# Re-timing the third token chunk's routing one-hots in the tail loops, with two buffers for the split routing weights and tile-plan scratch moved into shared scratch

A Trainium2 kernel in raw Bass, reviewed for correctness before it was run.

## The reference

~~~python
import numpy as np
import jax
import jax.numpy as jnp
def _softmax(x, axis=-1):
    return jax.nn.softmax(x, axis=axis)
def _gelu(x):
    return jax.nn.gelu(x, approximate=True)
def _silu(x):
    return jax.nn.silu(x)
def _sigmoid(x):
    return jax.nn.sigmoid(x)
def _layernorm(x, axis=-1, eps=1e-05):
    m = jnp.mean(x, axis=axis, keepdims=True)
    v = jnp.var(x, axis=axis, keepdims=True)
    return (x - m) / jnp.sqrt(v + eps)
def _scatter_add(tgt, idx, src, axis=0):
    return tgt.at[idx].add(src)
def _segment_sum(src, seg, n):
    return jax.ops.segment_sum(src, seg, n)
kernel_name = 'mk_adj_ffn_d1_adj_r2_484092'
def setup_inputs(seed: int=0):
    np.random.seed(seed)
    _w = jnp.asarray
    def _rec_inputs():
        import jax
        import jax.numpy as jnp
        _gk = jax.random.key(seed)
        x = -8.776e-05 + 1 * jax.random.normal(jax.random.fold_in(_gk, 1), (2048, 256), jnp.float32)
        _a = jax.random.bernoulli(jax.random.fold_in(_gk, 2), 0.0078125, (2048, 2048))
        _a = jnp.logical_or(_a, jnp.swapaxes(_a, -1, -2))
        _a = jnp.logical_or(_a, jnp.eye(2048, dtype=bool))
        _af = _a.astype(jnp.float32)
        _af = _af * jax.random.uniform(jax.random.fold_in(_gk, 3), (2048, 2048), jnp.float32, 0.05, 1)
        adj = _af
        return (x, adj)
    x, adj = _rec_inputs()
    def _L0_gnn_setup():
        import jax, jax.numpy as jnp
        import numpy as np
        N, NFEAT, NHID = (5000, 256, 256)
        key = jax.random.key(seed)
        ks = jax.random.split(key, 8)
        x = jax.random.normal(ks[0], (N, NFEAT), dtype=jnp.float32)
        adj = jax.random.uniform(ks[1], (N, N), dtype=jnp.float32)
        s = 1.0 / np.sqrt(NFEAT)
        W1 = jax.random.uniform(ks[2], (NFEAT, NHID), jnp.float32, -s, s)
        b1 = jax.random.uniform(ks[3], (NHID,), jnp.float32, -s, s)
        sh = 1.0 / np.sqrt(NHID)
        W3 = jax.random.uniform(ks[4], (NHID, NHID), jnp.float32, -sh, sh)
        b3 = jax.random.uniform(ks[5], (NHID,), jnp.float32, -sh, sh)
        Wf = jax.random.uniform(ks[6], (NHID, NHID), jnp.float32, -sh, sh)
        bf = jax.random.uniform(ks[7], (NHID,), jnp.float32, -sh, sh)
        return {'x': x, 'adj': adj, 'W1': W1, 'b1': b1, 'W3': W3, 'b3': b3, 'Wf': Wf, 'bf': bf}
    _L0_gnn_all = _L0_gnn_setup()
    _L0_gnn_in = {k: v for k, v in _L0_gnn_all.items() if k in ('W1', 'b1', 'W3', 'b3', 'Wf', 'bf')}
    del _L0_gnn_all
    def _L0_ffn_setup():
        import jax, jax.numpy as jnp
        import numpy as np
        D = 256
        H = 1024
        E = 8
        TOPK = 2
        key = jax.random.key(seed)
        ks = jax.random.split(key, 5)
        s = 0.02
        x = jax.random.normal(ks[0], (4, 4096, D), dtype=jnp.float32)
        gate_w = jax.random.normal(ks[1], (D, E), dtype=jnp.float32) * s
        W1 = jax.random.normal(ks[2], (E, D, H), dtype=jnp.float32) * s
        W3 = jax.random.normal(ks[3], (E, D, H), dtype=jnp.float32) * s
        W2 = jax.random.normal(ks[4], (E, H, D), dtype=jnp.float32) * s
        return {'x': x, 'gate_w': gate_w, 'W1': W1, 'W2': W2, 'W3': W3}
    _L0_ffn_all = _L0_ffn_setup()
    _L0_ffn_in = {k: v for k, v in _L0_ffn_all.items() if k in ('gate_w', 'W1', 'W2', 'W3')}
    del _L0_ffn_all
    return {'x': x, 'adj': adj, 'L0_gnn_W1': _L0_gnn_in['W1'], 'L0_gnn_b1': _L0_gnn_in['b1'], 'L0_gnn_W3': _L0_gnn_in['W3'], 'L0_gnn_b3': _L0_gnn_in['b3'], 'L0_gnn_Wf': _L0_gnn_in['Wf'], 'L0_gnn_bf': _L0_gnn_in['bf'], 'L0_ffn_gate_w': _L0_ffn_in['gate_w'], 'L0_ffn_W1': _L0_ffn_in['W1'], 'L0_ffn_W2': _L0_ffn_in['W2'], 'L0_ffn_W3': _L0_ffn_in['W3']}
def reference(x, adj, L0_gnn_W1, L0_gnn_b1, L0_gnn_W3, L0_gnn_b3, L0_gnn_Wf, L0_gnn_bf, L0_ffn_gate_w, L0_ffn_W1, L0_ffn_W2, L0_ffn_W3):
    import jax
    import jax.numpy as jnp
    def _L0_gnn_ref(x, adj, W1, b1, W3, b3, Wf, bf):
        import jax, jax.numpy as jnp
        import numpy as np
        N, NFEAT, NHID = (5000, 256, 256)
        h = jax.nn.relu(adj @ (x @ W1) + b1)
        h = jax.nn.relu(adj @ (h @ W3) + b3)
        return jnp.tanh(h @ Wf + bf)
    def _L0_ffn_ref(x, gate_w, W1, W2, W3):
        import jax, jax.numpy as jnp
        import numpy as np
        D = 256
        H = 1024
        E = 8
        TOPK = 2
        B, S, _ = x.shape
        xt = x.reshape(-1, D)
        T = xt.shape[0]
        gate_logits = xt @ gate_w
        w, idx = jax.lax.top_k(gate_logits, TOPK)
        w = jax.nn.softmax(w, axis=1).astype(xt.dtype)
        comb = jnp.zeros((T, E), dtype=xt.dtype).at[jnp.arange(T)[:, None], idx].add(w)
        out = jnp.zeros_like(xt)
        for e in range(E):
            h = jax.nn.silu(xt @ W1[e]) * (xt @ W3[e])
            out = out + h @ W2[e] * comb[:, e:e + 1]
        return out.reshape(B, S, D)
    x = x + _L0_gnn_ref(_layernorm(x, axis=-1), adj, L0_gnn_W1, L0_gnn_b1, L0_gnn_W3, L0_gnn_b3, L0_gnn_Wf, L0_gnn_bf)
    x = x + _L0_ffn_ref(_layernorm(x, axis=-1)[None], L0_ffn_gate_w, L0_ffn_W1, L0_ffn_W2, L0_ffn_W3)[0]
    return x
_drawn_inputs = setup_inputs
def setup_inputs(seed=0):
    import zlib
    import numpy as np
    out = dict(_drawn_inputs(seed))
    spreads = {}
    factors = {'L0_gnn_b1': 2.864,
     'L0_gnn_b3': 8.0,
     'L0_gnn_bf': 5.287,
     'L0_ffn_gate_w': 3.53,
     'L0_ffn_W1': 3.215,
     'L0_ffn_W2': 3.12,
     'L0_ffn_W3': 3.107}
    for name, (base, spread) in spreads.items():
        noise = np.random.default_rng([zlib.crc32(name.encode()), seed]).standard_normal(out[name].shape)
        drawn = base * np.exp(spread * noise) if base else spread * noise
        out[name] = jnp.asarray(drawn.astype(out[name].dtype))
    for name, factor in factors.items():
        out[name] = (out[name] * factor).astype(out[name].dtype)
    return out
~~~

## The kernel before

This version passed the check below.

Parts that the change does not touch are left out, as marked.

~~~python
import concourse.bass as bass
from concourse import mybir
from concourse.alu_op_type import AluOpType as ALU
from contextlib import ExitStack
F32 = mybir.dt.float32
F32R = mybir.dt.float32r
BF16 = mybir.dt.bfloat16
I32 = mybir.dt.int32
U32 = mybir.dt.uint32
ACT = mybir.ActivationFunctionType
AX = mybir.AxisListType
def gnn_and_routed_ffn(nc, x, adj, W1, b1, W3, b3, Wf, bf, gate_w, EW1, EW2, EW3, out):
    P = nc.NUM_PARTITIONS
    N, D = x.shape
    E, _, H = EW1.shape
    KD = D // P
    KH = H // P
    NT = N // P
    CT = 4
    NC = NT // CT
    CW = CT * P
    TOPK = 2
    TILES = (TOPK * N + E * (P - 1)) // P
    EPS = 1e-5
    HW = 512
    RING = 3
    YR = 3
    TURN = 6
    assert TILES % YR == 0 and (TILES - 3) % TURN == 0 and NT * E == P and KD == 2
    table = nc.dram_tensor("ffn_in_rows", (N + P, D), F32).ap()
    ctx = ExitStack()
    with ctx:
        def sem(name):
            return ctx.enter_context(nc.semaphore(name))
        KB = 1024
        arena = ctx.enter_context(nc.sbuf_tensor("arena", [P, 202 * KB // 4], F32))
# ... lines 37 to 41 left out
        Z = at("Z", [P, 2, NT, D], F32R, 128)
# ... lines 43 to 63 left out
        EWS = 12 * H
# ... lines 65 to 72 left out
        def sb(name, shape, dt):
            return ctx.enter_context(nc.sbuf_tensor(name, shape, dt))
        ident = sb("ident", [P, P], F32)
        iota = sb("iota", [P, P], F32)
        tri = sb("tri", [P, P], BF16)
        ones_b = sb("ones_b", [P, P], BF16)
        bf_parts = sb("bf_parts", [2, D], F32R)
        one_rows = sb("one_rows", [2, P], F32R)
        gw = sb("gw", [P, KD, E], F32)
        bT = sb("bT", [P, 2, KD], F32)
        m_run = sb("m_run", [P, CT + 1, E], F32)
        pcol = sb("pcol", [P, 1], F32)
        idx = sb("idx", [P, TILES], I32)
        wt = sb("wt", [P, TILES], F32)
        idx_st = sb("idx_st", [P, YR, 1], I32)
        used = [0]
        def cut(*shape):
# ... lines 90 to 93 left out
            used[0] += n
            if len(shape) == 1:
                return v
            names = " ".join("abcd"[:len(shape)])
            return v.rearrange(f"p ({names}) -> p {names}", **dict(zip("abcd", shape)))
        stats = sb("stats", [P, CT, 6], F32)
        mv = sb("mv", [P, CT, 2], F32)
        std = sb("std", [P, CT], F32)
        rstd = sb("rstd", [P, CT], F32)
        m8 = cut(CT, E)
        ix8 = cut(CT, E).bitcast(U32)
        oh = cut(2, CT, E)
        ohpos = cut(2, CT, E)
        idxf = cut(2, CT)
        dlt = cut(CT)
        ex = cut(CT)
        wk = cut(2, CT)
        gsl = cut(2 * CT).bitcast(I32)
        qi = cut(2 * CT).bitcast(I32)
        si = cut(2 * CT).bitcast(I32)
        qf = cut(2 * CT)
        sf = cut(2 * CT)
        posk = cut(2, CT)
        cnt = cut(E)
        cnt_i = cut(E).bitcast(I32)
        tl = cut(2, E)
        end = cut(E)
        sq = cut(2)
        vcol = sb("vcol", [P, NT], F32)
        eq_q = sb("eq_q", [P, E], F32)
        kq = sb("kq", [P, 1], F32)
        bf_sign = sb("bf_sign", [2, 1], F32)
        m_bf = sb("m_bf", [P, 3, CT * E], BF16)
        whi = sb("whi", [P, 2, 2 * CT], F32R)
        info = at("info", [P, 2, P], F32, 184)
        sel = at("sel", [P, P], F32, 185)
        tmp_j = at("tmp_j", [P, 8 * P], F32, 186)
        oh_q2 = at("oh_q2", [P, 2, P], F32R, 190)
        oh_s2 = at("oh_s2", [P, 2, 3 * P], F32R, 191)
        oh_m2 = at("oh_m2", [P, 2, P], F32, 194)
        te_i = sb("te_i", [1, TILES + 2], I32)
        te_f = sb("te_f", [1, 4, TILES + 1], F32)
        bank = [ctx.enter_context(nc.psum_tensor(f"bank{i}", [P, HW], F32)) for i in range(8)]
        acc = [[bank[0], bank[1]], [bank[2], bank[3]]]
        tp = [bank[4], bank[5]]
        sm = [bank[6], bank[7]]
        x_p = [bank[2], bank[3]]
        info_p = bank[5]
        gate_p = bank[4][:, 0:CT * E]
        pos_p = bank[4][:, CT * E:2 * CT * E]
        cnt_p = bank[0][:, 0:E]
        sel_p = bank[1][:, 0:TILES]
        wt_p = bank[2][:, 0:TILES]
        def token_bank(c, i):
            return (sm + acc[c % 2])[i]
        def oh_slot(c, n):
            m = 2 * CT * c + n
            four = c >= NC - 2
            used = m - 1 if not four or (c == NC - 2 and n < 2) else m - 3
            q, mask, s3 = (oh_q, oh_m, oh_s) if not four or n % 4 < 2 else (oh_q2, oh_m2, oh_s2)
            return q[:, n % 2, :], mask[:, n % 2, :], s3[:, n % 2, :], used
        up_p = bank[0:4]
        heT_p = bank[4:6]
        y_p = bank[6]
        xe_p = bank[7]
        s_const = sem("s_const")
        s_zero = sem("s_zero")
        s_x = [sem(f"s_x_in{g}") for g in range(NC)]
        s_w1 = sem("s_W1_in")
        s_w = sem("s_weights_in")
        s_adj = [sem("s_adj_even"), sem("s_adj_odd")]
        s_pool = sem("s_pool_own")
        s_alone = sem("s_alone")
        s_dve = sem("s_dve_own")
        s_sqrt = sem("s_sqrt")
# ... lines 169 to 197 left out
        s_dlt = sem("s_gap")
        s_idxf = sem("s_choices")
        s_exp = sem("s_exp")
        s_m = sem("s_chosen")
        s_pos = sem("s_pos_psum")
        s_oh = sem("s_onehots")
        s_mask = sem("s_slot_mask")
        s_ohw = sem("s_weighted_onehots")
        s_inf = sem("s_info_mm")
        s_qs = sem("s_slot_of_choice")
        s_te = sem("s_tile_experts")
        s_whi = sem("s_expert_w_hi")
        s_cnt = sem("s_counts_psum")
        s_sel = sem("s_select")
        s_selp = sem("s_slots_psum")
        s_slots = sem("s_slots")
        s_raw = [sem(f"s_raw{i}") for i in range(3)]
        s_ew = sem("s_expert_w")
        s_xg = [sem(f"s_xg{i}") for i in range(YR)]
        s_xs = sem("s_xs")
        s_xep = sem("s_xe_psum")
        s_xehi = sem("s_xe_hi")
        s_xelo = sem("s_xe_lo")
        s_ab = sem("s_up_psum")
        s_sil = sem("s_silu")
        s_he = sem("s_he")
        s_hep = sem("s_heT_psum")
        s_hehi = sem("s_heT_hi")
        s_helo = sem("s_heT_lo")
        s_yp = sem("s_y_psum")
        s_y = sem("s_y")
        s_sc = sem("s_y_added")
        SLOTS = [NT + (10 if c == NC - 2 else 2) for c in range(NC)]
        HOT = [[NT + k for k in ((10, 10, 11, 11, 12, 12, 13, 13) if c == NC - 2 else (3, 4, 6, 7, 9, 10, 12, 13))]
               for c in range(NC)]
        STEPS = HOT[-1][-1] + 2
        S1 = NC * NT
        block = ctx.enter_context(nc.Block())
        def static(v):
            return isinstance(v, int)
        def expert_load(sp, e, n):
            w = (EW1, EW3, EW2)[n]
            k = (KD, KD, KH)[n]
            one = w[bass.ds(e, 1), :, :].rearrange("o (k p) d -> p (o k) d", k=k)
            sp.dma_start(w_raw[:, n, :].rearrange("p (k d) -> p k d", k=k), one).then_inc(s_raw[n], 16)
        def ew_part(buf, n, lo):
            o = buf * EWS
            if n == 2:
                return ew[:, o + 8 * H + 2 * H * lo:o + 8 * H + 2 * H * (lo + 1)]
            v = ew[:, o + 4 * H * lo:o + 4 * H * (lo + 1)].rearrange("p (k d) -> p k d", k=KD)
            return v[:, :, n * H:(n + 1) * H]
        def raw_part(n):
            raw = w_raw[:, n, :]
            return raw if n == 2 else raw.rearrange("p (k d) -> p k d", k=KD)
        def plan_of(engine, j):
            v = engine.value_load(te_i[0:1, bass.ds(j, 1)], min_val=0, max_val=12 * E * E - 1)
            return v % E, v // E % E, v // (E * E) % 4, v // (4 * E * E)
        def refill(engine, plan, n, third):
            e, _, _, fill = plan
            for buf in range(2):
                with engine.If(fill == buf + 1):
                    third(e + 1, buf, n)
        @block.sync
        def _(sp):
            xv = x.rearrange("(t p) d -> p t d", p=P)
            adj_rows = adj.rearrange("(t p) n -> t p n", p=P)
            def x_load(g):
# ... lines 265 to 313 left out
        def _(pool):
# ... lines 315 to 319 left out
            settle(nc.gpsimd.memset(ident[:, :], 0.0))
            nc.gpsimd.affine_select(out=ident[:, :], in_=ident[:, :], compare_op=ALU.not_equal, fill=1.0, base=0,
                                    pattern=[[-1, P]], channel_multiplier=1).then_inc(s_const, 1)
            nc.gpsimd.memset(zero_rows[:, :], 0.0).then_inc(s_const, 1)
            settle(nc.gpsimd.memset(ones_b[:, :], 1.0))
            settle(nc.gpsimd.affine_select(out=tri[:, :], in_=ones_b[:, :], compare_op=ALU.is_gt, fill=0.0, base=0,
                                           pattern=[[1, P]], channel_multiplier=-1))
            nc.gpsimd.iota(iota[:, :], pattern=[[1, P]], base=0, channel_multiplier=0,
# ... lines 328 to 333 left out
            settle(nc.gpsimd.memset(eq_q[:, :], 1.0))
            settle(nc.gpsimd.affine_select(out=eq_q[:, :], in_=eq_q[:, :], compare_op=ALU.is_ge, fill=0.0, base=0,
                                           pattern=[[-NT, E]], channel_multiplier=1))
            settle(nc.gpsimd.affine_select(out=eq_q[:, :], in_=eq_q[:, :], compare_op=ALU.is_ge, fill=0.0,
                                           base=NT - 1, pattern=[[NT, E]], channel_multiplier=-1)
                   )
# ... lines 340 to 396 left out
        def _(act):
# ... lines 398 to 409 left out
            def hi_of_block(s):
# ... lines 411 to 415 left out
                if layer == 0:
# ... lines 417 to 419 left out
                    nc.scalar.copy(blk, src).then_inc(s_adjT, 1)
                else:
                    nc.scalar.copy(dst, blk).then_inc(s_hi, 1)
            def hidden1(c, f):
                act.wait_ge(s_mm, NT * (c + 1))
                if c == 0:
                    act.wait_ge(s_zero, 32)
                    act.wait_ge(s_bf, 1)
                else:
                    act.wait_ge(s_z2p, CT * c)
                for out_f in (hTs[:, 0, f, :], hTf[:, 1, f, :]):
                    last = nc.scalar.activation(out_f, acc[c % 2][f][:, :], ACT.Relu, bias=bT[:, 0, f:f + 1])
                last.then_inc(s_h1, 1)
            def hidden2(c):
                act.wait_ge(s_mm, S1 + NT * (c + 1))
                if c >= 2:
                    act.wait_ge(s_up, CT * (c - 1))
                else:
                    act.wait_ge(s_z2p, NT)
                for f in range(KD):
                    last = nc.scalar.activation(hT[:, c % 2, f, :], acc[c % 2][f][:, :], ACT.Relu,
                                                bias=bT[:, 1, f:f + 1])
                last.then_inc(s_h2, 1)
            def z_hi(t):
                act.wait_ge(s_z2, t + 1)
                act.wait_ge(s_mm, S1 - NT + t + 1)
                nc.scalar.copy(Z[:, 0, t, :], z2[:, t, :]).then_inc(s_zhi, 1)
            def token_work(c, k):
                if k in (3, 4):
                    for i in (2 * k - 6, 2 * k - 5):
                        act.wait_ge(s_up, CT * c + i + 1)
                        if c >= 1:
                            act.wait_ge(s_x1st, 16 * c)
                        nc.scalar.activation(x1[:, i, :], token_bank(c, i)[:, 0:D], ACT.Tanh).then_inc(s_th, 1)
                if k == 7:
                    roots(NC + c + 1)
                if k in (10, 11):
                    for i in (2 * k - 20, 2 * k - 19):
                        act.wait_ge(s_xtp, NT + CT * c + i + 1)
                        nc.scalar.copy(xT[:, i, :, :],
                                       token_bank(c, i)[:, 0:D].rearrange("p (k n) -> p k n", k=KD)).then_inc(s_xt, 1)
                if k == NT:
                    act.wait_ge(s_dlt, c + 1)
                    nc.scalar.activation(ex[:, :], dlt[:, :], ACT.Exp).then_inc(s_exp, 1)
                for n in range(2 * CT):
                    if k == HOT[c][n] + 1:
                        _, mask, s3, _ = oh_slot(c, n)
                        act.wait_ge(s_mask, 2 * CT * c + n + 1)
                        for a in range(2):
                            last = nc.scalar.activation(s3[:, (a + 1) * P:(a + 2) * P], mask, ACT.Copy, scale=whi[:, a, n:n + 1].bitcast(F32))
                        last.then_inc(s_ohw, 1)
            roots(1)
            x_T(0)
            x_T(1)
            z1_hi(0)
            for s in range(2 * S1):
                layer, c, jb = s // S1, s % S1 // NT, s % NT
                if s == S1:
                    act.wait_ge(s_adjT, S1)
                hi_of_block(s)
                if s < NT - CT and s % CT == 1:
                    roots(2 + s // CT)
                if s == CT:
                    act.wait_ge(s_const, 2)
                    for rows in (table, out):
                        act.dma_start(rows[N:N + P, :], zero_rows[:, :]).then_inc(s_zero, 16)
                if s < NT - 1:
                    if s < NT - 2:
                        x_T(s + 2)
                    z1_hi(s + 1)
                if NT <= s < S1 + NT and jb in (1, 2):
                    hidden1(s // NT - 1, jb - 1)
                if jb == 1 and s > S1 + NT:
                    hidden2(c - 1)
                if layer == 0 and c == NC - 1 and 2 <= jb < NT - CT + 2:
                    z_hi(jb - 2)
                if layer == 1 and c == 0 and 7 <= jb < 7 + CT:
                    z_hi(NT - CT + jb - 7)
                if layer == 1 and c >= 2:
                    token_work(c - 2, NT + jb)
                if layer == 1 and c >= 1:
                    token_work(c - 1, jb)
            hidden2(NC - 1)
            for k in range(NT):
                token_work(NC - 2, NT + k)
                token_work(NC - 1, k)
            for k in range(NT, STEPS):
                token_work(NC - 1, k)
            act.wait_ge(s_exp, NC)
            nc.scalar.activation(dlt[:, :], ex[:, :], ACT.Silu).then_inc(s_alone, 1)
            def xe_hi(j):
                act.wait_ge(s_xep, j + 1)
                if not (static(j) and j == 0):
                    act.wait_ge(s_ab, 2 * j)
                nc.scalar.copy(xeT[:, 0, :, :], xe_p[:, 0:D].rearrange("p (k n) -> p k n", k=KD)).then_inc(s_xehi, 1)
            def y_out(j, u):
                act.wait_ge(s_yp, j + 1)
                if not static(j) or j >= YR:
                    act.wait_ge(s_sc, 16 * (j - YR + 1))
                nc.scalar.copy(idx_st[:, u, :], idx[:, bass.ds(j, 1)])
                nc.scalar.activation(y_st[:, u, :], y_p[:, 0:D], ACT.Copy,
                                     scale=wt[:, bass.ds(j, 1)]).then_inc(s_y, 1)
            def third_hi(e, buf, n):
                act.wait_ge(s_raw[n], 16 * (e + 1))
                nc.scalar.copy(ew_part(buf, n, 0), raw_part(n)).then_inc(s_whi, 1)
            def tile(j, u, plan=None):
                for h in range(2):
                    if plan:
                        refill(nc.scalar, plan, h, third_hi)
                    act.wait_ge(s_ab, 2 * j + h + 1)
                    if not (static(j) and j == 0):
                        act.wait_ge(s_he, 2 * j + h - 1)
                    nc.scalar.activation(sil[:, h, :], up_p[h][:, :], ACT.Silu).then_inc(s_sil, 1)
                if not (static(j) and j == TILES - 1):
                    xe_hi(j + 1)
                if not (static(j) and j == 0):
                    y_out(j - 1, (u - 1) % YR)
                for h in range(2):
                    act.wait_ge(s_hep, 2 * j + h + 1)
                    nc.scalar.copy(heT[:, 0, CT * h:CT * (h + 1), :],
# ... lines 540 to 561 left out
        def _(dve):
# ... lines 563 to 600 left out
            def lo_of_block(s):
                layer, c, jb = s // S1, s % S1 // NT, s % NT
                if layer == 0:
                    dve.wait_ge(s_adjT, s + 1)
                else:
                    dve.wait_ge(s_hi, s + 1)
                hi = ring[:, s % RING, 0, :].bitcast(F32).rearrange("p (i n) -> p i n", i=CT)
# ... lines 608 to 628 left out
            def tile_counts(n):
                tq = tmp_j[:, 0:2 * E].rearrange("p (a e) -> p a e", a=2)
                if n == 0:
                    dve.wait_ge(s_cnt, 1)
# ... lines 633 to 663 left out
            def one_hot(c, n):
                m = 2 * CT * c + n
                t = CT * c + n % CT
                if n == 0:
                    dve.wait_ge(s_qs, c + 1)
                q, mask, s3, mapped = oh_slot(c, n)
                if c == NC - 2 and n in (2, 3):
                    dve.wait_ge(s_mm, 2 * S1)
                elif mapped > 0:
                    dve.wait_ge(s_inf, mapped)
                nc.vector.tensor_scalar(q, iota[:, :], qf[:, n:n + 1], None, ALU.is_equal)
                nc.vector.tensor_scalar(mask, iota[:, :], sf[:, n:n + 1], None, ALU.is_equal).then_inc(s_mask, 1)
                nc.vector.tensor_scalar(s3[:, 0:P], iota[:, :], sf[:, n:n + 1], vcol[:, t:t + 1],
                                        ALU.is_equal, ALU.mult).then_inc(s_oh, 1)
                if c == NC - 1:
                    tile_counts(n)
            def token_work(c, k):
# ... lines 681 to 709 left out
                    dve.wait_ge(s_idxf, c + 1)
                    io = iota[:, 0:E].unsqueeze(1).to_broadcast([P, 2 * CT, E])
                    ohv = oh[:, :, :, :].rearrange("p k i e -> p (k i) e")
                    settle(nc.vector.tensor_tensor(ohv, io, bc(idxf.rearrange("p k i -> p (k i)"), E), ALU.is_equal))
                    if c >= 1:
                        settle(nc.vector.tensor_copy(m_run[:, 0, :], m_run[:, CT, :]))
                    mb = m_bf[:, 0, :].rearrange("p (i e) -> p i e", e=E)
                    settle(nc.vector.tensor_tensor(mb, oh[:, 0, :, :], oh[:, 1, :, :], ALU.add))
                    for i in range(CT):
                        settle(nc.vector.tensor_tensor(m_run[:, i + 1, :], m_run[:, i, :], mb[:, i, :], ALU.add))
                    nc.vector.tensor_copy(m_bf[:, 2, 0:E], m_run[:, CT, :])
                    nc.vector.tensor_copy(m_bf[:, 1, :].rearrange("p (i e) -> p i e", e=E),
                                          m_run[:, 0:CT, :]).then_inc(s_m, 1)
                if k == SLOTS[c]:
                    dve.wait_ge(s_pos, c + 1)
                    for k2 in range(2):
                        last = nc.vector.tensor_tensor(ohpos[:, k2, :, :], oh[:, k2, :, :],
                                                       pos_p.rearrange("p (i e) -> p i e", e=E), ALU.mult)
                    settle(last)
                    settle(nc.vector.tensor_reduce(posk[:, :, :], ohpos[:, :, :, :], AX.X, ALU.add))
                    dve.wait_ge(s_exp, c + 1)
                    nc.vector.tensor_scalar(wk[:, 1, :], ex[:, :], 1.0, None, ALU.add)
                    settle(nc.vector.scalar_tensor_tensor(
                        out=gsl[:, :], in0=idxf.rearrange("p k i -> p (k i)"), scalar=float(N),
                        in1=posk.rearrange("p k i -> p (k i)"), op0=ALU.mult, op1=ALU.add))
                    shift = P.bit_length() - 1
                    nc.vector.reciprocal(wk[:, 0, :], wk[:, 1, :])
                    nc.vector.tensor_scalar(qi[:, :], gsl[:, :], shift, None, ALU.logical_shift_right)
                    settle(nc.vector.tensor_scalar(si[:, :], gsl[:, :], P - 1, None, ALU.bitwise_and))
                    nc.vector.tensor_tensor(wk[:, 1, :], ex[:, :], wk[:, 0, :], ALU.mult)
                    nc.vector.tensor_copy(qf[:, :], qi[:, :])
                    settle(nc.vector.tensor_copy(sf[:, :], si[:, :]))
                    wkf = wk.rearrange("p k i -> p (k i)")
                    settle(nc.vector.tensor_copy(whi[:, 0, :], wkf))
                    nc.vector.tensor_tensor(whi[:, 1, :], wkf, whi[:, 0, :].bitcast(F32),
                                            ALU.subtract).then_inc(s_qs, 1)
                for n in range(2 * CT):
                    if k == HOT[c][n]:
                        one_hot(c, n)
            def split_bf():
                dve.wait_ge(s_w, 7 * 16)
                sign = bf_sign[:, :]
                nc.vector.tensor_scalar(one_rows[:, :], iota[0:2, :], 0.0, 1.0, ALU.mult, ALU.add)
                nc.vector.tensor_scalar(sign, pcol[0:2, :], -2.0, 1.0, ALU.mult, ALU.add)
                settle(nc.vector.tensor_copy(bf_hi[:, :], bf_in[:, :]))
                settle(nc.vector.tensor_scalar(bf_hi[:, :], bf_hi[:, :].bitcast(F32), sign, None, ALU.mult))
                nc.vector.scalar_tensor_tensor(out=bf_parts[:, :], in0=bf_in[:, :], scalar=pcol[0:2, :],
                                               in1=bf_hi[:, :].bitcast(F32), op0=ALU.mult, op1=ALU.add).then_inc(s_bf, 1)
            dve.wait_ge(s_const, 3)
            for part in range(3):
                x_norm(0, part)
                if part == 0:
                    dve.wait_ge(s_w1, 16)
                    settle(nc.vector.tensor_copy(W1s[:, 0, :, :], Wg[:, 0, :, :]))
                    nc.vector.tensor_tensor(W1s[:, 1, :, :], Wg[:, 0, :, :], W1s[:, 0, :, :].bitcast(F32),
                                            ALU.subtract).then_inc(s_w1s, 1)
            x_T_lo(0)
            x_T_lo(1)
            x_norm(1, 0)
            z1_lo(0)
            for s in range(2 * S1):
                layer, c, jb = s // S1, s % S1 // NT, s % NT
                if s == S1:
                    dve.wait_ge(s_adjT, S1)
                lo_of_block(s)
                if s < NT - CT - 1 and (s + 1) % CT < 3:
                    x_norm(1 + (s + 1) // CT, (s + 1) % CT)
                if s < NT - 2:
                    x_T_lo(s + 2)
                if s < NT - 1:
                    z1_lo(s + 1)
                if s == NT - 5:
                    dve.wait_ge(s_const, 4)
                    split_bf()
                if s == NT - 3:
                    settle(nc.vector.tensor_copy(W3s[:, 0, :, :], Wg[:, 1, :, :]))
                    nc.vector.tensor_tensor(W3s[:, 1, :, :], Wg[:, 1, :, :], W3s[:, 0, :, :].bitcast(F32),
                                            ALU.subtract).then_inc(s_w3s, 1)
                if NT <= s < S1 + NT:
                    before = s // NT - 1
                    if jb == 3:
                        h_lo(before)
                    if jb in (5, 6):
                        z2_out(CT * before + 2 * jb - 10)
                        z2_out(CT * before + 2 * jb - 9)
                if layer == 0 and c == NC - 1 and 2 <= jb < NT - CT + 2:
                    z_lo(jb - 2)
                if layer == 1 and c == 0 and 7 <= jb < 7 + CT:
                    z_lo(NT - CT + jb - 7)
                if layer == 1 and c >= 2:
                    token_work(c - 2, NT + jb)
                if layer == 1 and c >= 1:
                    token_work(c - 1, jb)
            for k in range(NT):
                token_work(NC - 2, NT + k)
                token_work(NC - 1, k)
            for k in range(NT, STEPS):
                token_work(NC - 1, k)
            dve.wait_ge(s_inf, 2 * NT)
            nc.vector.tensor_copy(info[:, 0, :], info_p[:, 0:P]).then_inc(s_sel, 1)
            settle(nc.vector.tensor_copy(info[:, 1, :], info_p[:, P:2 * P]))
            nc.vector.tensor_tensor(info[:, 1, :], info[:, 1, :], info_p[:, 2 * P:3 * P], ALU.add).then_inc(s_sel, 1)
            dve.wait_ge(s_selp, 1)
            pad = tmp_j[:, 640:640 + TILES]
            settle(nc.vector.tensor_scalar(pad, sel_p, 0.0, pcol[:, :], ALU.is_equal, ALU.mult))
            nc.vector.scalar_tensor_tensor(out=idx[:, :], in0=pad, scalar=float(N), in1=sel_p,
                                           op0=ALU.add, op1=ALU.subtract).then_inc(s_slots, 1)
            dve.wait_ge(s_selp, 2)
            nc.vector.tensor_copy(wt[:, :], wt_p)
            TU = TILES + 1
            cmp = tmp_j[0:1, 16:16 + TU * (E - 1)].rearrange("p (j e) -> p j e", e=E - 1)
            te, use, fill, wk_t = (te_f[:, a, :] for a in range(4))
            ej = end[0:1, 0:E - 1].unsqueeze(1).to_broadcast([1, TU, E - 1])
            settle(nc.vector.tensor_tensor(cmp, ej, bc(iota[0:1, 0:TU], E - 1), ALU.is_le))
            nc.vector.tensor_scalar(use, iota[0:1, 0:TU], end[0:1, E - 1:E], None, ALU.is_lt)
            nc.vector.tensor_scalar(wk_t, iota[0:1, 0:TU], end[0:1, E - 1:E], 2.0, ALU.is_equal, ALU.mult)
            settle(nc.vector.tensor_reduce(te, cmp, AX.X, ALU.add))
            nc.vector.tensor_tensor(use, use, wk_t, ALU.add)
            nc.vector.memset(fill[:, 0:1], 0.0)
            settle(nc.vector.tensor_scalar(te_i[:, 0:TU], te, 1.0, None, ALU.add))
            nc.vector.tensor_tensor(fill[:, 1:TU], te[:, 1:TU], te[:, 0:TU - 1], ALU.subtract)
            nc.vector.tensor_scalar(wk_t, te, float(E - 2), None, ALU.is_le)
            settle(nc.vector.tensor_scalar(te_i[:, 0:TU], te_i[:, 0:TU], 1, None, ALU.bitwise_and))
            settle(nc.vector.tensor_tensor(fill, fill, wk_t, ALU.mult))
            settle(nc.vector.tensor_copy(wk_t, te_i[:, 0:TU]))
            settle(nc.vector.scalar_tensor_tensor(out=fill, in0=wk_t, scalar=1.0, in1=fill,
                                                  op0=ALU.add, op1=ALU.mult))
            settle(nc.vector.scalar_tensor_tensor(out=fill, in0=fill, scalar=4.0, in1=use,
                                                  op0=ALU.mult, op1=ALU.add))
            settle(nc.vector.tensor_scalar(fill, fill, float(E), None, ALU.mult))
            settle(nc.vector.tensor_tensor(fill[:, 1:TU], fill[:, 1:TU], te[:, 0:TU - 1], ALU.add))
            settle(nc.vector.scalar_tensor_tensor(out=te_i[:, 0:TU], in0=fill, scalar=float(E), in1=te,
                                                  op0=ALU.mult, op1=ALU.add))
            nc.vector.tensor_copy(te_i[:, TU:TU + 1], end[0:1, E - 1:E]).then_inc(s_te, 1)
            def row_copy(j, u, i):
                dve.wait_ge(s_xg[u], 16 * (i + 1))
                if not (static(j) and j == 0):
                    dve.wait_ge(s_xep, j)
                nc.vector.tensor_copy(xs[:, :], xg[:, bass.ds(j, 1), :].rearrange("p o d -> p (o d)")).then_inc(s_xs, 1)
            def xe_lo(j):
                dve.wait_ge(s_xehi, j + 1)
                nc.vector.tensor_tensor(xeT[:, 1, :, :], xe_p[:, 0:D].rearrange("p (k n) -> p k n", k=KD),
                                        xeT[:, 0, :, :].bitcast(F32), ALU.subtract).then_inc(s_xelo, 1)
            def third_lo(e, buf, n):
                dve.wait_ge(s_whi, 3 * e + n + 1)
# ... lines 855 to 897 left out
        def _(pe):
# ... lines 899 to 929 left out
            def product(s):
# ... lines 931 to 936 left out
                if jb == 0 and n >= 2:
                    if n - 2 < NC:
                        pe.wait_ge(s_h1, KD * (n - 1))
                    else:
                        pe.wait_ge(s_h2, n - 1 - NC)
                    if n >= NC + 2:
# ... lines 943 to 964 left out
            def slot_map(c, n):
                m = 2 * CT * c + n
                pe.wait_ge(s_oh, m + 1)
                pe.wait_ge(s_ohw, m + 1)
                q, _, s3, _ = oh_slot(c, n)
                nc.tensor.matmul(info_p[:, 0:3 * P], q, s3, start=(m == 0),
                                 stop=(m == 2 * NT - 1)).then_inc(s_inf, 1)
            def token_work(c, k):
                if k in (2, 3):
                    for i in (2 * k - 4, 2 * k - 3):
# ... lines 975 to 997 left out
                            last = nc.tensor.matmul(gate_p[:, i * E:(i + 1) * E], xT[:, i, f, :], gw[:, f, :],
                                                    start=(f == 0), stop=(f == KD - 1))
                        last.then_inc(s_gate, 1)
                if k == NT:
                    pe.wait_ge(s_m, c + 1)
                    nc.tensor.matmul(pos_p, tri[:, :], m_bf[:, 0, :], start=True, stop=False)
                    nc.tensor.matmul(pos_p, ones_b[:, :], m_bf[:, 1, :], start=False, stop=True).then_inc(s_pos, 1)
                for n in range(2 * CT):
                    if k == HOT[c][n] + 1:
                        slot_map(c, n)
            for t in range(2):
                x_T(t)
            z1_rows(0)
            transpose_block(0)
            transpose_block(1)
            for s in range(2 * S1):
                layer, c, jb = s // S1, s % S1 // NT, s % NT
                if s == NT:
                    pe.wait_ge(s_w, 7 * 16)
                if s < NT - 1:
                    if s < NT - 2:
                        x_T(s + 2)
                    z1_rows(s + 1)
                if s + 2 < S1:
                    transpose_block(s + 2)
                product(s)
                if NT <= s < S1 + NT and jb in (4, 5):
                    z2_rows(CT * (s // NT - 1) + 2 * jb - 8)
                    z2_rows(CT * (s // NT - 1) + 2 * jb - 7)
                if layer == 1 and c >= 2:
                    token_work(c - 2, NT + jb)
                if layer == 1 and c >= 1:
                    token_work(c - 1, jb)
            for k in range(NT):
                token_work(NC - 2, NT + k)
                token_work(NC - 1, k)
            token_work(NC - 1, NT)
            nc.tensor.matmul(cnt_p, ones_b[:, :], m_bf[:, 2, 0:E], start=True, stop=True).then_inc(s_cnt, 1)
            for k in range(NT + 1, STEPS):
                token_work(NC - 1, k)
            for a, b in enumerate((sel_p, wt_p)):
                pe.wait_ge(s_sel, a + 1)
                nc.tensor.matmul(b, info[:, a, :], sel[:, 0:TILES], start=True, stop=True).then_inc(s_selp, 1)
            def rows_T(j):
                pe.wait_ge(s_xs, j + 1)
                if not (static(j) and j == 0):
                    pe.wait_ge(s_xelo, j)
                for k in range(KD):
                    last = nc.tensor.transpose(xe_p[:, k * P:(k + 1) * P], xs[:, k * P:(k + 1) * P], ident[:, :])
                last.then_inc(s_xep, 1)
            def three(out_ap, k0, k1, stat, w_at):
                for k in range(k0, k1):
                    for sl, wl in ((0, 0), (0, 1), (1, 0)):
                        last = nc.tensor.matmul(out_ap, stat[:, sl, k, :], w_at(k, wl),
                                                start=(k == k0 and sl == wl == 0), stop=(k == k1 - 1 and sl == 1))
                return last
            def up_from(j, buf):
                for h in range(2):
                    if not (static(j) and j == 0):
                        pe.wait_ge(s_he, 2 * j - 1 + h)
                    for m in range(2):
                        o = buf * EWS + m * H + h * HW
                        last = three(up_p[2 * m + h][:, :], 0, KD, xeT,
                                     lambda k, lo: ew[:, o + 4 * H * lo + 2 * H * k:][:, 0:HW])
                    last.then_inc(s_ab, 1)
            def down_from(buf):
                o = buf * EWS + 8 * H
                three(y_p[:, 0:D], 0, KH, heT, lambda k, lo: ew[:, o + 2 * H * lo + D * k:][:, 0:D]).then_inc(s_yp, 1)
            def up(j, e):
                pe.wait_ge(s_ew, 3 * e + 2)
                pe.wait_ge(s_xelo, j + 1)
                side = e % 2
                for buf in range(2):
# ... lines 1071 to 1094 left out
            def middle(j, plan, last=False):
# ... lines 1096 to 1099 left out
                with nc.tensor.If(following[2] == 1):
                    up(j + 1, following[0])
                    if last:
                        pe.wait_ge(s_xelo, TILES)
                    else:
                        rows_T(j + 2)
                return following
# ... lines 1107 to 1126 left out
_INS = ['x', 'adj', 'L0_gnn_W1', 'L0_gnn_b1', 'L0_gnn_W3', 'L0_gnn_b3', 'L0_gnn_Wf', 'L0_gnn_bf', 'L0_ffn_gate_w',
        'L0_ffn_W1', 'L0_ffn_W2', 'L0_ffn_W3']
def kernel(**inputs):
# ... lines 1130 to 1134 left out
    for name in _INS:
        a = np.ascontiguousarray(inputs[name])
        arrays[f"in_{name}"] = a
        args.append(nc.dram_tensor(f"in_{name}", a.shape, mybir.dt.from_np(a.dtype), kind="ExternalInput").ap())
    n, d = inputs['x'].shape
    o = nc.dram_tensor("out_0", (n + nc.NUM_PARTITIONS, d), F32, kind="ExternalOutput").ap()
# ... lines 1141 to 1144 left out
~~~

## The change

The change takes the one-hot work of chunk `NC - 2` off the busy stretch where the last chunk is normalised and gated, and issues it as two groups of four, at steps 12 and 16 of the tail. To reach the later group, the tail loops on ScalarE, VectorE and TensorE run both chunks for all `STEPS`. The second group now overlaps the last chunk's slot computation, so the split weights get one buffer per chunk parity in `whi2`. The small tile-plan rows `te_f` move into unused columns of `tmp_j`, which frees SBUF.

~~~diff
--- before.py
+++ after.py
@@ -123,17 +123,16 @@
         eq_q = sb("eq_q", [P, E], F32)
         kq = sb("kq", [P, 1], F32)
         bf_sign = sb("bf_sign", [2, 1], F32)
         m_bf = sb("m_bf", [P, 3, CT * E], BF16)
-        whi = sb("whi", [P, 2, 2 * CT], F32R)
+        whi2 = sb("whi2", [P, 2, 2, 2 * CT], F32R)
         info = at("info", [P, 2, P], F32, 184)
         sel = at("sel", [P, P], F32, 185)
         tmp_j = at("tmp_j", [P, 8 * P], F32, 186)
         oh_q2 = at("oh_q2", [P, 2, P], F32R, 190)
         oh_s2 = at("oh_s2", [P, 2, 3 * P], F32R, 191)
         oh_m2 = at("oh_m2", [P, 2, P], F32, 194)
         te_i = sb("te_i", [1, TILES + 2], I32)
-        te_f = sb("te_f", [1, 4, TILES + 1], F32)
         bank = [ctx.enter_context(nc.psum_tensor(f"bank{i}", [P, HW], F32)) for i in range(8)]
         acc = [[bank[0], bank[1]], [bank[2], bank[3]]]
         tp = [bank[4], bank[5]]
         sm = [bank[6], bank[7]]
@@ -227,9 +226,9 @@
         s_yp = sem("s_y_psum")
         s_y = sem("s_y")
         s_sc = sem("s_y_added")
         SLOTS = [NT + (10 if c == NC - 2 else 2) for c in range(NC)]
-        HOT = [[NT + k for k in ((10, 10, 11, 11, 12, 12, 13, 13) if c == NC - 2 else (3, 4, 6, 7, 9, 10, 12, 13))]
+        HOT = [[NT + k for k in ((12, 12, 12, 12, 16, 16, 16, 16) if c == NC - 2 else (3, 4, 6, 7, 9, 10, 12, 13))]
                for c in range(NC)]
         STEPS = HOT[-1][-1] + 2
         S1 = NC * NT
         block = ctx.enter_context(nc.Block())
@@ -465,9 +464,9 @@
                     if k == HOT[c][n] + 1:
                         _, mask, s3, _ = oh_slot(c, n)
                         act.wait_ge(s_mask, 2 * CT * c + n + 1)
                         for a in range(2):
-                            last = nc.scalar.activation(s3[:, (a + 1) * P:(a + 2) * P], mask, ACT.Copy, scale=whi[:, a, n:n + 1].bitcast(F32))
+                            last = nc.scalar.activation(s3[:, (a + 1) * P:(a + 2) * P], mask, ACT.Copy, scale=whi2[:, c % 2, a, n:n + 1].bitcast(F32))
                         last.then_inc(s_ohw, 1)
             roots(1)
             x_T(0)
             x_T(1)
@@ -499,12 +498,10 @@
                     token_work(c - 2, NT + jb)
                 if layer == 1 and c >= 1:
                     token_work(c - 1, jb)
             hidden2(NC - 1)
-            for k in range(NT):
+            for k in range(STEPS):
                 token_work(NC - 2, NT + k)
-                token_work(NC - 1, k)
-            for k in range(NT, STEPS):
                 token_work(NC - 1, k)
             act.wait_ge(s_exp, NC)
             nc.scalar.activation(dlt[:, :], ex[:, :], ACT.Silu).then_inc(s_alone, 1)
             def xe_hi(j):
@@ -739,8 +736,9 @@
                     nc.vector.tensor_tensor(wk[:, 1, :], ex[:, :], wk[:, 0, :], ALU.mult)
                     nc.vector.tensor_copy(qf[:, :], qi[:, :])
                     settle(nc.vector.tensor_copy(sf[:, :], si[:, :]))
                     wkf = wk.rearrange("p k i -> p (k i)")
+                    whi = whi2[:, c % 2, :, :]
                     settle(nc.vector.tensor_copy(whi[:, 0, :], wkf))
                     nc.vector.tensor_tensor(whi[:, 1, :], wkf, whi[:, 0, :].bitcast(F32),
                                             ALU.subtract).then_inc(s_qs, 1)
                 for n in range(2 * CT):
@@ -799,12 +797,10 @@
                 if layer == 1 and c >= 2:
                     token_work(c - 2, NT + jb)
                 if layer == 1 and c >= 1:
                     token_work(c - 1, jb)
-            for k in range(NT):
+            for k in range(STEPS):
                 token_work(NC - 2, NT + k)
-                token_work(NC - 1, k)
-            for k in range(NT, STEPS):
                 token_work(NC - 1, k)
             dve.wait_ge(s_inf, 2 * NT)
             nc.vector.tensor_copy(info[:, 0, :], info_p[:, 0:P]).then_inc(s_sel, 1)
             settle(nc.vector.tensor_copy(info[:, 1, :], info_p[:, P:2 * P]))
@@ -817,9 +813,9 @@
             dve.wait_ge(s_selp, 2)
             nc.vector.tensor_copy(wt[:, :], wt_p)
             TU = TILES + 1
             cmp = tmp_j[0:1, 16:16 + TU * (E - 1)].rearrange("p (j e) -> p j e", e=E - 1)
-            te, use, fill, wk_t = (te_f[:, a, :] for a in range(4))
+            te, use, fill, wk_t = (tmp_j[0:1, 700 + TU * a:700 + TU * (a + 1)] for a in range(4))
             ej = end[0:1, 0:E - 1].unsqueeze(1).to_broadcast([1, TU, E - 1])
             settle(nc.vector.tensor_tensor(cmp, ej, bc(iota[0:1, 0:TU], E - 1), ALU.is_le))
             nc.vector.tensor_scalar(use, iota[0:1, 0:TU], end[0:1, E - 1:E], None, ALU.is_lt)
             nc.vector.tensor_scalar(wk_t, iota[0:1, 0:TU], end[0:1, E - 1:E], 2.0, ALU.is_equal, ALU.mult)
@@ -1027,14 +1023,14 @@
                 if layer == 1 and c >= 2:
                     token_work(c - 2, NT + jb)
                 if layer == 1 and c >= 1:
                     token_work(c - 1, jb)
-            for k in range(NT):
+            for k in range(NT + 1):
                 token_work(NC - 2, NT + k)
                 token_work(NC - 1, k)
-            token_work(NC - 1, NT)
             nc.tensor.matmul(cnt_p, ones_b[:, :], m_bf[:, 2, 0:E], start=True, stop=True).then_inc(s_cnt, 1)
             for k in range(NT + 1, STEPS):
+                token_work(NC - 2, NT + k)
                 token_work(NC - 1, k)
             for a, b in enumerate((sel_p, wt_p)):
                 pe.wait_ge(s_sel, a + 1)
                 nc.tensor.matmul(b, info[:, a, :], sel[:, 0:TILES], start=True, stop=True).then_inc(s_selp, 1)
~~~

## The check

The check is the build for the chip, then a run in the instruction-level simulator with its race detector on. The run must end, and the outputs must be finite and agree with the reference within bounds. The ways it can end:

A. it passes
B. a data race: two accesses to the same memory (SBUF, PSUM or DRAM) that nothing orders, a PSUM bank conflict among them
C. a semaphore race: a wait that different increments can meet, or an increment or clear that is not ordered with a wait and can change what the wait sees
D. deadlock or hang: instructions wait on each other for ever, whether the build finds the cycle, the simulator stops, or the run times out
E. NaN or inf turns up in an output or on the way
F. wrong values: finite, but they differ from the reference by more than the check allows
G. a read of memory that was never written or still holds another tile's data, or an access out of bounds
H. the build refuses the kernel: no space, an operand or instruction that the hardware rules do not allow, or a check of the builder such as low-precision accumulation
I. the chip stops the program with an error

## The review, before the run

Sizes: NT=16, CT=4, NC=4, E=8, TILES=39, TU=40, STEPS=31. `HOT[2]` is now 28×4 and 32×4. `HOT[3]` stays 19, 20, 22, 23, 25, 26, 28, 29.

**Coverage.** The main loop runs chunk 2 for k=0..15 and the tail runs it for 16..46. VectorE builds at tail steps 12 and 16. ScalarE and TensorE follow at 13 and 17. TensorE's tail is `range(NT + 1)`, then the count matmul, then `NT + 1..STEPS`, so step 17 is included. All 32 `slot_map` calls run, which satisfies `dve.wait_ge(s_inf, 2 * NT)`. The order of m stays monotone: m=16..19 at step 13, 20..23 at step 17, and 24 at step 20. `s_oh`, `s_mask`, `s_ohw` and `s_inf` therefore keep their meaning, as do `start=(m == 0)` and the accumulation order.

**One-hot slots.**
- n=0,1 of chunk 2 reuse the slots of m=14,15 and wait for 15 and 16.
- n=2,3 wait for `s_mm` at 2*S1.
- n=4..7 wait for 17..20, which TensorE supplies at step 13.
- Chunk 3, n=0..3, waits for 21..24, supplied at step 17.
- Each `s_inf` also implies that ScalarE finished with the mask, because `slot_map` waits on `s_ohw`.

**Deadlock.** VectorE step 16 needs TensorE step 13, which needs ScalarE step 13, which needs VectorE step 12. Apart from VectorE's own `s_qs` from step 10, step 12 itself waits only for main-loop products and chunk 1 maps. VectorE step 19 needs TensorE step 17, which needs ScalarE step 17 and VectorE step 16. Every edge points back in time.

**`qf`, `sf`.** They are written for chunk 2 at step 10 and last read at step 16. Chunk 3 overwrites them at step 18 on the same engine.

**`whi2`.** ScalarE reads chunk 2's weights at step 17, after its `s_exp` for chunk 3 at step 16, so one buffer would race with VectorE's step 18 write. Parity separates them. Chunk 3's write to half 1 follows chunk 1's reads: VectorE has already waited for `s_inf` ≥ 17, which implies `s_ohw` ≥ 17. Chunk 2's write to half 0 follows `s_inf` ≥ 14, so chunk 0's reads are done. The read is ordered by `s_mask`, after VectorE's own `s_qs` wait.

**`tmp_j`.** The plan rows take columns 700..859 of 1024. `cmp` takes 16..295 and `pad` 640..678, so they are disjoint. The other visible use is also on VectorE and comes earlier. The 4 KiB from 186 ends where `oh_q2` starts at 190. Shapes stay [1, 40].

**Space.** `whi2` adds 64 bytes per partition and `te_f` frees 640.

**Other chunk 3 buffers.** `dlt`, `ex` and `m_bf` depend on waits made in chunk 2's slot step (`s_exp`, `s_pos`), which has not moved. `cnt_p` follows the `s_m` wait.

**Least trusted place.** `gate_p` and `pos_p` share bank 4. VectorE reads chunk 2's `pos_p` at step 10, and TensorE writes chunk 3's `gate_p` around steps 11 to 13, in lines not shown in full. Previously `slot_map(2, 0)` at step 11 waited on `s_oh`, which put those gate matmuls after the `pos_p` read. That wait now comes at step 13. If the gates issue earlier, an explicit wait, for instance on `s_qs`, must order them. The Trainium skill's PSUM page says accesses by two engines to one bank and quadrant collide even at different columns. The visible code does not close this. In time the read should come well first, because the gates also need transposes and ScalarE copies. The kernel generally writes its own waits for reused banks.

Numerics are unchanged: same values, same sum order, no new uninitialised read.

Chances: A 0.68, B 0.19, C 0.02, D 0.03, E 0.01, F 0.03, G 0.02, H 0.02, I 0.00.

Forecast: A

## The result

The version passed the check.

## An earlier try

An earlier version of this change failed with a data race:

~~~text
RaceCondition: Single-core race (core 0)
WRITE(whi) without proper synchronization with prior op READ(whi) which is Activation instruction #351, but this WRITE is only synchronized with Activation instructions through #350.
Prior Instruction I-1299 : ACT Activation wait:S[s_slot_mask]>=21 out=[dt.float32r@oh_s_59_set+128:[[768, 128], [1, 128]]] in=[dt.float32@oh_m_69_set:[[256, 128], [1, 128]], 0, dt.float32@whi_set+4:[[16, 128], [1, 1]], 0] func=ActivationFunctionType.Copy 
Current Instruction I-2974 : DVE TensorCopy wait:S[s_dve_own]>=102 out=[dt.float32r@whi_set:[[16, 128], [1, 8]]] in=[dt.float32@route_70_set+208:[[512, 128], [1, 8]]]  update:S[s_dve_own]++1
~~~

From that version to this one:

~~~diff
--- before.py
+++ after.py
@@ -118,27 +118,26 @@
         cnt_i = cut(E).bitcast(I32)
         tl = cut(2, E)
         end = cut(E)
         sq = cut(2)
         vcol = sb("vcol", [P, NT], F32)
         eq_q = sb("eq_q", [P, E], F32)
         kq = sb("kq", [P, 1], F32)
         bf_sign = sb("bf_sign", [2, 1], F32)
         m_bf = sb("m_bf", [P, 3, CT * E], BF16)
-        whi = sb("whi", [P, 2, 2 * CT], F32R)
+        whi2 = sb("whi2", [P, 2, 2, 2 * CT], F32R)
         info = at("info", [P, 2, P], F32, 184)
         sel = at("sel", [P, P], F32, 185)
         tmp_j = at("tmp_j", [P, 8 * P], F32, 186)
         oh_q2 = at("oh_q2", [P, 2, P], F32R, 190)
         oh_s2 = at("oh_s2", [P, 2, 3 * P], F32R, 191)
         oh_m2 = at("oh_m2", [P, 2, P], F32, 194)
         te_i = sb("te_i", [1, TILES + 2], I32)
-        te_f = sb("te_f", [1, 4, TILES + 1], F32)
         bank = [ctx.enter_context(nc.psum_tensor(f"bank{i}", [P, HW], F32)) for i in range(8)]
         acc = [[bank[0], bank[1]], [bank[2], bank[3]]]
         tp = [bank[4], bank[5]]
         sm = [bank[6], bank[7]]
         x_p = [bank[2], bank[3]]
         info_p = bank[5]
         gate_p = bank[4][:, 0:CT * E]
         pos_p = bank[4][:, CT * E:2 * CT * E]
         cnt_p = bank[0][:, 0:E]
@@ -460,19 +459,19 @@
                                        token_bank(c, i)[:, 0:D].rearrange("p (k n) -> p k n", k=KD)).then_inc(s_xt, 1)
                 if k == NT:
                     act.wait_ge(s_dlt, c + 1)
                     nc.scalar.activation(ex[:, :], dlt[:, :], ACT.Exp).then_inc(s_exp, 1)
                 for n in range(2 * CT):
                     if k == HOT[c][n] + 1:
                         _, mask, s3, _ = oh_slot(c, n)
                         act.wait_ge(s_mask, 2 * CT * c + n + 1)
                         for a in range(2):
-                            last = nc.scalar.activation(s3[:, (a + 1) * P:(a + 2) * P], mask, ACT.Copy, scale=whi[:, a, n:n + 1].bitcast(F32))
+                            last = nc.scalar.activation(s3[:, (a + 1) * P:(a + 2) * P], mask, ACT.Copy, scale=whi2[:, c % 2, a, n:n + 1].bitcast(F32))
                         last.then_inc(s_ohw, 1)
             roots(1)
             x_T(0)
             x_T(1)
             z1_hi(0)
             for s in range(2 * S1):
                 layer, c, jb = s // S1, s % S1 // NT, s % NT
                 if s == S1:
                     act.wait_ge(s_adjT, S1)
@@ -732,18 +731,19 @@
                         in1=posk.rearrange("p k i -> p (k i)"), op0=ALU.mult, op1=ALU.add))
                     shift = P.bit_length() - 1
                     nc.vector.reciprocal(wk[:, 0, :], wk[:, 1, :])
                     nc.vector.tensor_scalar(qi[:, :], gsl[:, :], shift, None, ALU.logical_shift_right)
                     settle(nc.vector.tensor_scalar(si[:, :], gsl[:, :], P - 1, None, ALU.bitwise_and))
                     nc.vector.tensor_tensor(wk[:, 1, :], ex[:, :], wk[:, 0, :], ALU.mult)
                     nc.vector.tensor_copy(qf[:, :], qi[:, :])
                     settle(nc.vector.tensor_copy(sf[:, :], si[:, :]))
                     wkf = wk.rearrange("p k i -> p (k i)")
+                    whi = whi2[:, c % 2, :, :]
                     settle(nc.vector.tensor_copy(whi[:, 0, :], wkf))
                     nc.vector.tensor_tensor(whi[:, 1, :], wkf, whi[:, 0, :].bitcast(F32),
                                             ALU.subtract).then_inc(s_qs, 1)
                 for n in range(2 * CT):
                     if k == HOT[c][n]:
                         one_hot(c, n)
             def split_bf():
                 dve.wait_ge(s_w, 7 * 16)
                 sign = bf_sign[:, :]
@@ -808,19 +808,19 @@
             dve.wait_ge(s_selp, 1)
             pad = tmp_j[:, 640:640 + TILES]
             settle(nc.vector.tensor_scalar(pad, sel_p, 0.0, pcol[:, :], ALU.is_equal, ALU.mult))
             nc.vector.scalar_tensor_tensor(out=idx[:, :], in0=pad, scalar=float(N), in1=sel_p,
                                            op0=ALU.add, op1=ALU.subtract).then_inc(s_slots, 1)
             dve.wait_ge(s_selp, 2)
             nc.vector.tensor_copy(wt[:, :], wt_p)
             TU = TILES + 1
             cmp = tmp_j[0:1, 16:16 + TU * (E - 1)].rearrange("p (j e) -> p j e", e=E - 1)
-            te, use, fill, wk_t = (te_f[:, a, :] for a in range(4))
+            te, use, fill, wk_t = (tmp_j[0:1, 700 + TU * a:700 + TU * (a + 1)] for a in range(4))
             ej = end[0:1, 0:E - 1].unsqueeze(1).to_broadcast([1, TU, E - 1])
             settle(nc.vector.tensor_tensor(cmp, ej, bc(iota[0:1, 0:TU], E - 1), ALU.is_le))
             nc.vector.tensor_scalar(use, iota[0:1, 0:TU], end[0:1, E - 1:E], None, ALU.is_lt)
             nc.vector.tensor_scalar(wk_t, iota[0:1, 0:TU], end[0:1, E - 1:E], 2.0, ALU.is_equal, ALU.mult)
             settle(nc.vector.tensor_reduce(te, cmp, AX.X, ALU.add))
             nc.vector.tensor_tensor(use, use, wk_t, ALU.add)
             nc.vector.memset(fill[:, 0:1], 0.0)
             settle(nc.vector.tensor_scalar(te_i[:, 0:TU], te, 1.0, None, ALU.add))
             nc.vector.tensor_tensor(fill[:, 1:TU], te[:, 1:TU], te[:, 0:TU - 1], ALU.subtract)
~~~

## Which parts matter

Each of these was run through the same check:

- the change without its part at lines 135 to 231 (from `te_f = sb("te_f", [1, 4, TILES + 1], F32)`) of the kernel before: passed the check

## Why

The riskiest place is the split routing weights. Steps below are trips `k` of the tail loops.

**Weights.** With `HOT[2]` at 28 and 32, VectorE builds chunk 2's second group at step 16. ScalarE scales it at step 17, reading `whi2[:, c % 2, a, n:n + 1]`. VectorE writes chunk 3's weights at step 18, because `SLOTS[3]` is `NT + 2`.

In the printed code, the wait before that write that reaches furthest into ScalarE's stream is `dve.wait_ge(s_exp, c + 1)`. Chunk 3's `Exp` runs at ScalarE step 16, one instruction before the step 17 copies. That wait therefore does not cover the reads.

The earlier try shows this with one buffer. Its reader waits for `s_slot_mask` >= 21, which is 8*2 + 4 + 1, so it is n=4 of chunk 2. It is Activation #351, and the write was ordered only through #350, which by code order is that `Exp`. In the kernel before, chunk 2's last scaled copies came at step 14, ahead of the `Exp`, so one buffer sufficed.

Two halves by `c % 2` put the conflicting write in the other half. Each half is then reused safely:
- Half 1: chunk 3 overwrites chunk 1. At step 16, VectorE has waited for `s_inf` >= 17 (m=20, `m - 3`). `slot_map` waits on `s_ohw`, so chunk 1's reads, m=8..15, are done.
- Half 0: chunk 2 overwrites chunk 0. Chunk 1's last one-hot waited for 14, and chunk 0 ends at m=7.

**Slot columns.** `qf` and `sf` are read for chunk 2 at step 16 and overwritten at step 18, both on VectorE. At step 19 or later the second group would take chunk 3's slots (not run).

**Trips.** The old tail ran chunk 2 only for `range(NT)`, so steps 16 and 17 would not exist. The new loops reach them on all three engines, including TensorE's second loop with `token_work(NC - 2, NT + k)`. Without that line `s_inf` would stop at 20, and VectorE would wait for 21 at chunk 3's first one-hot: a hang (not run). With it, VectorE step 16, ScalarE step 17, TensorE step 17 and VectorE step 19 follow one another without a cycle.

**Scratch.** With TU=40, `cmp` covers columns 16..295 of `tmp_j`, `pad` 640..678 and the plan rows 700..859, out of 1024. The rows are written and read on VectorE.

**The left-out run.** Lines 135 to 231 hold both the deletion of `te_f` and the new `HOT`. Without them the kernel passed. So the two weight buffers, the longer loops and the `tmp_j` rows also work with the old timing. `te_f` and `whi2` also fit together, so deleting `te_f` was not needed for space.

**Not settled.** Moving chunk 2's first `slot_map` from step 11 to 13 delayed a TensorE wait that comes after VectorE's read of `pos_p`. Chunk 3's writes to `gate_p`, also in bank 4, lose that cover if they are issued between those steps. The pass shows that the detector found no conflict, but the gate matmuls' waits are in lines left out. What next occupies the memory under `tmp_j` is also left out.

## On a chip

No run on a chip is shown. The Trainium skill's page "PSUM — Partial Sum Buffer" says that two engines in one bank and quadrant at once raise an error even at different columns. Whether a chip keeps the `pos_p` read and the `gate_p` writes apart therefore rests on waits in lines left out; the pass in the simulator is evidence for them, not a run on a chip.

## The review in hindsight

The forecast was right. The deciding step was "ScalarE reads chunk 2's weights at step 17, after its `s_exp` for chunk 3 at step 16, so one buffer would race with VectorE's step 18 write", followed by closing both halves with `s_inf` counts. The earlier try failed at exactly that pair of instructions.

The largest doubt, `gate_p` against `pos_p` in bank 4, was a sound question: the change does delay a wait that may have stood between them, and the lines that would answer it are left out.

One real gap is in the scratch check. "The other visible use is also on VectorE and comes earlier" looks only backward. The plan rows now live in `tmp_j` until `s_te`, later than `cmp` did, and after `s_slots` has been raised. A later tenant of those columns released by an earlier semaphore could overwrite them. The review should have listed this as open; the pass found no such overlap.

## What to carry to other kernels

When work moves to a later step, look for the semaphore that used to cover its reads. A wait on an instruction that once came after the reads stops covering them when they slip behind it, even by one instruction, as the earlier try shows. When adding a second buffer, prove the reuse of each half separately, with counts. When a loop's steps are extended, check that every engine with work in the new ones reaches them.
